# A change to a kernel

A Trainium2 kernel in raw Bass. Each change is traced through the code before it is run; then its result is given, and at the end why.

## The inputs

From the reference program:

~~~python
kernel_name = 'mk_adj_resnorm_d2_adj_r2_83e2f4'
~~~

The reference program's inputs, by name, type and shape:

~~~text
x: float32 [16, 512, 384]
adj: float32 [16, 512, 512]
L0_gnn_wq: float32 [384, 384]
L0_gnn_bq: float32 [384]
L0_gnn_wk: float32 [384, 384]
L0_gnn_bk: float32 [384]
L0_gnn_wv: float32 [384, 384]
L0_gnn_bv: float32 [384]
L0_gnn_wo: float32 [384, 384]
L0_gnn_bo: float32 [384]
L0_gnn_w1: float32 [384, 1536]
L0_gnn_b1: float32 [1536]
L0_gnn_w2: float32 [1536, 384]
L0_gnn_b2: float32 [384]
L0_gnn_alpha1: float32 [384]
L0_gnn_gamma1: float32 [384]
L0_gnn_alpha2: float32 [384]
L0_gnn_gamma2: float32 [384]
L1_gnn_Wq: float32 [384, 384]
L1_gnn_Wk: float32 [384, 384]
L1_gnn_Wv: float32 [384, 384]
L1_gnn_bv: float32 [384]
L1_gnn_Wo: float32 [384, 384]
L1_gnn_bo: float32 [384]
~~~

## The kernel

This version passes the check below. Parts that the changes do not touch are left out, as marked.

~~~python
from contextlib import ExitStack
import concourse.bass as bass
from concourse import mybir
P = 128
ALU = mybir.AluOpType
ACT = mybir.ActivationFunctionType
AX = mybir.AxisListType
F32 = mybir.dt.float32
F32R = mybir.dt.float32r
RMS_EPS = 1e-6
LN_EPS = 1e-5
class Layer:
    def __init__(self, name, heads, dim, passes, adj_factor, rms, guard):
        self.name, self.H, self.dh, self.passes = name, heads, dim, passes
        self.adj_factor, self.rms, self.guard = adj_factor, rms, guard
        D = heads * dim
        self.rows = 2 * dim if passes == 2 else 4 * dim
        self.lo_at = 64 if dim > 32 else 32
        self.per_tile = 2 if dim > 32 else 4
        self.row_step = P // self.per_tile
        self.NT = heads // self.per_tile
        self.v_halves_added = passes == 2
        self.wo_pieces = [(h // self.per_tile, (h % self.per_tile) * self.row_step, dim, h * dim) for h in range(heads)]
        self.tile_dims = P // heads if passes == 2 else dim
        self.tile_heads = P // self.tile_dims
# ... lines 26 to 28 left out
        else:
            self.q_to = [(0, 0, 0), (0, 0, dim), (1, 0, 2 * dim), (1, 0, 3 * dim)]
            self.k_to = [(0, 1, 0), (1, 1, dim), (0, 1, 2 * dim), (1, 1, 3 * dim)]
        self.stacks = 1 + len({s for _, s, _ in self.k_to})
    def ctx_rows(self, head):
        row = (head % self.per_tile) * self.row_step
        return row, row + self.dh
def attention_layer(nc, L, x, adj, w, ident_d, out):
    B, N, D = x.shape
    H, dh, NT, M3, QT = L.H, L.dh, L.NT, D // P, N // P
# ... lines 39 to 52 stand in the diff
    with ExitStack() as ctx:
        def sb(name, shape, dt=F32):
            return ctx.enter_context(nc.sbuf_tensor(f"{L.name}_{name}", shape, dt))
        def sem(name):
            return ctx.enter_context(nc.semaphore(f"{L.name}_{name}"))
        wq_h, wk_h, wv_h = (sb(n, [P, M3, D], F32R) for n in ("wq_h", "wk_h", "wv_h"))
# ... lines 59 to 73 stand in the diff
            k_sum, head_mask = sb("k_sum", [P, M3]), sb("head_mask", [P, L.tile_heads])
# ... lines 75 to 87 stand in the diff
        spread, rstd = sb("spread", [P, QT]), sb("rstd", [P, QT])
        ring = ctx.enter_context(nc.psum_tensor(f"{L.name}_ring", [P, RING, N], F32))
        pt_ps = ctx.enter_context(nc.psum_tensor(f"{L.name}_pt_ps", [P, 2, QT, HALF * P], F32))
        pv_ps = ctx.enter_context(nc.psum_tensor(f"{L.name}_pv_ps", [P, N], F32))
        const_in, consts_set, w_hi, w_lo, bias_set = (sem(n) for n in ("const_in", "consts_set", "w_hi", "w_lo", "bias_set"))
        norm_begun, sum_begun = sem("norm_begun"), sem("sum_begun")
        x_loaded, adj_loaded, x_kept = sem("x_loaded"), sem("adj_loaded"), sem("x_kept")
        bank_full = sem("bank_full")
        xt_hi, xt_lo = sem("xt_hi"), sem("xt_lo")
        qk_hi, qk_lo = sem("qk_hi"), sem("qk_lo")
        q_copied, k_copied = sem("q_copied"), sem("k_copied")
        v_sum, v_hi, v_lo = sem("v_sum"), sem("v_hi"), sem("v_lo")
        k_summed, k_sum_hi, k_sum_split, score_sums, adj_summed, sums_tested = (
            sem(n) for n in ("k_summed", "k_sum_hi", "k_sum_split", "score_sums", "adj_summed", "sums_tested"))
        s_ready, p_exp, keep_ready, inv_ready, p_norm = (sem(n) for n in ("s_ready", "p_exp", "keep_ready", "inv_ready", "p_norm"))
        pt_full, pt_hi, pt_lo = sem("pt_full"), sem("pt_hi"), sem("pt_lo")
        pv_full, ctx_part, ctx_done = sem("pv_full"), sem("ctx_part"), sem("ctx_done")
        ctx_hi, ctx_lo_done = sem("ctx_hi"), sem("ctx_lo_done")
        y_bias, y_res, y_stat, spread_made, rstd_ready, y_scaled, y_ready, y_stored = (
            sem(n) for n in ("y_bias", "y_res", "y_stat", "spread_made", "rstd_ready", "y_scaled", "y_ready", "y_stored"))
        block = ctx.enter_context(nc.Block())
# ... lines 109 to 115 stand in the diff
        n_const = 3 + len(L.wo_pieces) + 3 + (4 if L.rms else 0) + (1 if L.guard else 0)
        halves = [("wq", wq_h, wq_l), ("wk", wk_h, wk_l), ("wv", wv_h, wv_l), ("wo", wo_h, wo_l)]
        x_t = x.rearrange("b (t p) d -> b p t d", p=P)
# ... lines 119 to 121 left out
        def _(sp):
            sp.wait_ge(consts_set, 1)
            for name in ("wq", "wk", "wv"):
# ... lines 125 to 131 stand in the diff
                sp.dma_start(head_mask[:], w["head_mask"]).then_inc(const_in, 16)
            if L.rms:
                sp.dma_start(bq[:], w["bq"]).then_inc(const_in, 16)
                sp.dma_start(bk[:], w["bk"]).then_inc(const_in, 16)
                sp.dma_start(al_row[:], w["alpha"]).then_inc(const_in, 16)
                sp.dma_start(ga_row[:], w["gamma"]).then_inc(const_in, 16)
# ... lines 138 to 144 stand in the diff
                        if L.tile_heads == H:
                            heads, d = slice(0, H), m * L.tile_dims
                        else:
                            heads, d = slice(m * L.tile_heads, (m + 1) * L.tile_heads), 0
                        for half, s, top in to:
# ... lines 150 to 168 stand in the diff
            batch(B - 1, False, True)
            sp.wait_ge(y_ready, B * QT)
            sp.dma_start(out_t[B - 1], y[:]).then_inc(y_stored, 16)
# ... lines 172 to 184 stand in the diff
            def batch(i, first):
                if not first:
                    pow_of(i - 1)
                for h in range(H):
                    for u in range(2):
                        pool.wait_ge(inv_ready, i * (2 * H) + (2 * h + u + 1))
                        if L.guard:
                            pool.wait_ge(keep_ready, i * (2 * H) + (2 * h + u + 1))
                        pool.sem_inc(norm_begun, 1)
                        for t in (2 * u, 2 * u + 1):
                            place = probs[:, (QT * h + t) % PR]
                            pool.tensor_scalar(out=place, in0=place,
                                               scalar1=row_inv[:, h % 2, t:t + 1],
                                               scalar2=row_keep[:, h % 2, t:t + 1] if L.guard else 1.0,
                                               op0=ALU.mult, op1=ALU.mult).then_inc(p_norm, 1)
                    if h == H // 2:
                        pool.wait_ge(x_kept, i * 16 + 16)
                        for t in range(QT):
                            pool.tensor_tensor(out=y[:, t], in0=y[:, t], in1=bo_row[:], op=ALU.add).then_inc(y_bias, 1)
# ... lines 204 to 206 left out
            pow_of(B - 1)
        def split_by_act(act):
            act.wait_ge(const_in, 16 * n_const)
            for name, hi, lo in halves:
                act.activation(hi[:], raw[name], ACT.Copy, scale=q_scale if name == "wq" else 1.0).then_inc(w_hi, 1)
        @block.scalar
        def _(act):
            split_by_act(act)
# ... lines 215 to 243 stand in the diff
                    if k >= PR:
                        act.wait_ge(pt_full, i * (2 * H) + ((k - PR) // 2 + 1))
                    act.activation(probs[:, k % PR], neg_s[:, k % NR], ACT.Exp, scale=-1.0,
                                   bias=neg_max[:, h % 2, t:t + 1],
                                   accum_out=row_sum[:, h % 2, t:t + 1]).then_inc(p_exp, 1)
                def pt_half(h, u):
                    act.wait_ge(pt_full, i * (2 * H) + (2 * h + u + 1))
                    if h:
                        act.wait_ge(pv_full, i * (2 * H) + (2 * h + u - 1))
# ... lines 253 to 260 stand in the diff
                    if 1 <= s <= H:
                        pt_half(s - 1, 0)
                    if s < H:
# ... lines 264 to 286 stand in the diff
                dve.wait_ge(w_hi, k + 1)
                dve.scalar_tensor_tensor(out=lo[:], in0=raw[name], scalar=q_scale if name == "wq" else 1.0,
# ... lines 289 to 294 stand in the diff
                    dve.tensor_scalar(out=spread[:], in0=mean_var[:, :, 1], scalar1=1.0 / D, scalar2=RMS_EPS,
                                      op0=ALU.mult, op1=ALU.add).then_inc(spread_made, 1)
                    dve.wait_ge(rstd_ready, i + 1)
                    for t in range(QT):
                        dve.scalar_tensor_tensor(out=y[:, t], in0=y[:, t], scalar=rstd[:, t:t + 1], in1=al_row[:],
                                                 op0=ALU.mult, op1=ALU.mult).then_inc(y_scaled, 1)
                    for t in range(QT):
                        dve.wait_ge(y_scaled, i * QT + (t + 1))
                        dve.tensor_tensor(out=y[:, t], in0=y[:, t], in1=ga_row[:], op=ALU.add).then_inc(y_ready, 1)
                else:
                    for t in range(QT):
                        dve.wait_ge(y_res, i * QT + (QT + t + 1))
                        dve.bn_stats(stat[:, t], y[:, t]).then_inc(y_stat, 1)
                    for t in range(QT):
                        dve.wait_ge(y_stat, i * QT + (t + 1))
                        dve.sem_inc(sum_begun, 1)
                        dve.bn_aggr(mean_var[:, t], stat[:, t]).then_inc(y_scaled, 1)
                    dve.wait_ge(y_scaled, i * QT + QT)
                    dve.tensor_scalar(out=spread[:], in0=mean_var[:, :, 1], scalar1=LN_EPS, scalar2=None,
                                      op0=ALU.add).then_inc(spread_made, 1)
                    dve.wait_ge(rstd_ready, i + 1)
# ... lines 316 to 350 stand in the diff
                    if t:
# ... lines 352 to 370 stand in the diff
                        dve.wait_ge(p_exp, i * (QT * H) + (k - NR + 1))
                    if L.guard and h >= 2:
                        dve.wait_ge(keep_ready, i * (2 * H) + (2 * (h - 2) + t // 2 + 1))
                    dve.sem_inc(sum_begun, 1)
                    dve.tensor_tensor_reduce(out=neg_s[:, k % NR], in0=ring[:, n % RING], in1=adj_sb[:, t],
                                             scale=-L.adj_factor, scalar=3.0e38, op0=ALU.add, op1=ALU.min,
                                             accum_out=neg_max[:, h % 2, t:t + 1]).then_inc(s_ready, 1)
                def inverses(h, u):
                    two = slice(2 * u, 2 * u + 2)
                    dve.wait_ge(p_exp, i * (QT * H) + (QT * h + 2 * u + 2))
                    if L.guard:
                        if h == 0 and u == 0:
                            dve.wait_ge(sums_tested, i * QT + QT)
                        dve.scalar_tensor_tensor(out=row_keep[:, h % 2, two], in0=neg_max[:, h % 2, two], scalar=0.0,
                                                 in1=sum_nonzero[:, two, h], op0=ALU.not_equal,
                                                 op1=ALU.max).then_inc(keep_ready, 1)
                    dve.reciprocal(row_inv[:, h % 2, two], row_sum[:, h % 2, two]).then_inc(inv_ready, 1)
                def pt_half(h, u):
                    cols = slice(u * HALF * P, (u + 1) * HALF * P)
                    dve.wait_ge(pt_hi, i * (2 * H) + (2 * h + u + 1))
                    dve.tensor_tensor(out=pt_l[:, :, cols], in0=pt_ps[:, u], in1=pt_h[:, :, cols],
# ... lines 392 to 402 stand in the diff
                        sum_scores(s + 1, 0)
                    if s + 1 < H:
                        sum_scores(s + 1, 1)
                    if 1 <= s <= H:
                        pt_half(s - 1, 0)
                    if s < H:
                        inverses(s, 0)
# ... lines 410 to 417 stand in the diff
                        pt_half(s - 1, 1)
                    if s + 1 < H:
# ... lines 420 to 505 stand in the diff
                        if not L.v_halves_added:
                            pe.matmul(to, v_hl[:, t, h, dh:2 * dh], pt_h[:, t, cols], start=False, stop=False)
                        last = pe.matmul(to, hi, pt_l[:, t, cols], start=False, stop=(t == QT - 1))
                    last.then_inc(pv_full, 1)
                def transposed(h, u):
# ... lines 511 to 513 left out
                    for c in range(QT):
                        for k in range(HALF):
                            last = pe.transpose(pt_ps[:, u, c, k * P:(k + 1) * P],
# ... lines 517 to 524 left out
                for s in range(H + 2):
# ... lines 526 to 530 left out
                        weigh(s - 2, 1)
                    if s + 1 < H:
# ... lines 533 to 553 stand in the diff
    M3, QT = D // P, N // P
    RING = 4
    LAG = 2
    R = M3 + FT
    with ExitStack() as ctx:
        def sb(name, shape, dt=F32):
            return ctx.enter_context(nc.sbuf_tensor(f"ff_{name}", shape, dt))
        def sem(name):
            return ctx.enter_context(nc.semaphore(f"ff_{name}"))
# ... lines 563 to 569 left out
        at_h, at_l = sb("at_h", [P, M3, N], F32R), sb("at_l", [P, M3, N], F32R)
# ... lines 571 to 575 left out
        ring = ctx.enter_context(nc.psum_tensor("ff_ring", [P, RING, N], F32))
        sums = ctx.enter_context(nc.psum_tensor("ff_sums", [P, QT, N], F32))
        const_in, consts_set, w_hi, w_lo = (sem(n) for n in ("const_in", "consts_set", "w_hi", "w_lo"))
        a_loaded, a_kept, x_loaded, x_gamma = (sem(n) for n in ("a_loaded", "a_kept", "x_loaded", "x_gamma"))
        bank_full, xt_hi, xt_lo, h_lin, h_mul, h_hi, h_lo = (
            sem(n) for n in ("bank_full", "xt_hi", "xt_lo", "h_lin", "h_mul", "h_hi", "h_lo"))
        down_done, sums_full = sem("down_done"), sem("sums_full")
        y_sum, y_res, y_square, y_scaled, y_mixed, y_stat, y_aggr, spread_made, rstd_ready, y_ready, y_stored = (
# ... lines 584 to 595 left out
            def batch(i, first, last):
                if not first:
                    sp.wait_ge(y_res, i * QT)
                sp.wait_ge(a_loaded, i * 16 + 16)
                sp.dma_start(a_res[:], a_in[:]).then_inc(a_kept, 16)
                if not last:
                    sp.wait_ge(bank_full, i * R + M3)
                    sp.wait_ge(a_kept, i * 16 + 16)
                    sp.dma_start(a_in[:], a_t[i + 1]).then_inc(a_loaded, 16)
                if not first:
                    sp.wait_ge(y_mixed, i * QT)
                sp.dma_start(x_res[:], x_t[i]).then_inc(x_loaded, 16)
                if not first:
                    sp.wait_ge(y_ready, i * QT)
                    sp.dma_start(out_t[i - 1], y[:]).then_inc(y_stored, 16)
# ... lines 611 to 652 left out
            def batch(i, first, last):
                for f in range(FT + 1):
                    if f < FT:
                        n = M3 + f
                        act.wait_ge(bank_full, i * R + (n + 1))
                        act.activation(tanh[:, f % 2], ring[:, n % RING], ACT.Tanh, scale=0.5, bias=b1_half[:, f:f + 1])
                        act.activation(lin[:, f % 2], ring[:, n % RING], ACT.Identity,
                                       bias=b1[:, f:f + 1]).then_inc(h_lin, 1)
                    if f:
                        g = f - 1
                        act.wait_ge(h_mul, i * FT + (g + 1))
                        if g >= 3:
                            act.wait_ge(down_done, i * (FT - 1) + (g - 2))
                        elif not first and g < 2:
                            act.wait_ge(down_done, i * (FT - 1) + (g - 1))
                        elif not first:
                            act.wait_ge(sums_full, i * QT)
                        act.activation(hid_h[:, g % 3], act_f[:, g % 2], ACT.Copy).then_inc(h_hi, 1)
                    if f == 3 and not first:
                        squares_of(i - 1)
                if not last:
                    x_transposed(i + 1)
# ... lines 675 to 733 left out
            def batch(i, first, second, last):
                for f in range(FT + 1):
                    if f < FT:
                        dve.wait_ge(h_lin, i * FT + (f + 1))
                        if f >= 2 or not first:
                            dve.wait_ge(h_lo, i * FT + (f - 1))
                        dve.scalar_tensor_tensor(out=act_f[:, f % 2], in0=tanh[:, f % 2], scalar=1.0, in1=lin[:, f % 2],
                                                 op0=ALU.add, op1=ALU.mult).then_inc(h_mul, 1)
                    if f:
                        g = f - 1
                        dve.wait_ge(h_hi, i * FT + (g + 1))
                        dve.tensor_tensor(out=hid_l[:, g % 3], in0=act_f[:, g % 2], in1=hid_h[:, g % 3],
                                          op=ALU.subtract).then_inc(h_lo, 1)
                    if not first and f < FT:
                        finish_part(i - 1, f, second)
                if not last:
                    x_transposed(i + 1)
                if not first:
                    finish_part(i - 1, FT, second)
                for t in range(QT):
                    if not first:
                        dve.wait_ge(y_res, i * QT - (QT - 1) + t)
                    dve.wait_ge(sums_full, i * QT + (t + 1))
                    dve.tensor_tensor(out=total[:, t], in0=sums[:, t, 0:D], in1=b2_row[:], op=ALU.add).then_inc(y_sum, 1)
# ... lines 758 to 817 left out
def build(nc, a, out, B, N, D):
# ... lines 819 to 827 left out
    attention_layer(nc, Layer("a1", 12, 32, 1, 2.0, False, True), x2, a["adj"],
                    dict({k: a[f"L1_gnn_{n}"] for k, n in (("wq", "Wq"), ("wk", "Wk"), ("wv", "Wv"), ("wo", "Wo"),
                                                           ("bv", "bv"), ("bo", "bo"))}, head_mask=a["head_mask"]),
                    a["ident"], out)
# ... lines 832 to 838 stand in the diff
    import numpy as _np
    import concourse.bacc as _bacc
# ... lines 841 to 843 left out
    inputs = dict(inputs, ident=_np.eye(P, dtype=_np.float32),
                  head_mask=_np.tile(_np.eye(4, dtype=_np.float32), (32, 1)))
    arrays, args = {}, {}
    for name, v in inputs.items():
        v = _np.asarray(v)
        if name in ROWS:
            v = _np.broadcast_to(v, (P, v.shape[0]))
        elif name in TRANSPOSED:
            v = v.T
        if name in BY_DIMENSION:
            v = _np.moveaxis(v.reshape(*v.shape[:-1], 8, 3, 16), -3, -1).reshape(v.shape)
        if name in BY_DIMENSION_1:
# ... lines 856 to 861 stand in the diff
    B, N, D = inputs["x"].shape
    out = nc.dram_tensor("out_0_dram", (B, N, D), _mybir.dt.float32, kind="ExternalOutput").ap()
    build(nc, args, out, B, N, D)
    r = _run(nc, [arrays], core_ids=[0])
    return r.results[0]["out_0_dram"]
~~~

## The check

Each version is built for the chip and then run in the instruction-level simulator with its race detector on. The run must end, and the outputs must be finite and agree with the reference within bounds. A version can fail by a data race, a semaphore race, a deadlock, NaN or inf, wrong values, a read of memory that it has not written, or a refusal by the build. The simulator fills memory that was never written with NaN and refuses most reads of bytes that still belong to an earlier tile.

## Change 1, to the kernel above

~~~diff
--- before.py
+++ after.py
@@ -39,14 +39,21 @@
     SCALE = (float(dh) ** -0.5) if L.rms else (float(D) ** -0.5)
     q_scale = SCALE / L.adj_factor
     HALF = QT // 2
-    XT, QK, VV, SS = 0, M3, M3 + 2 * M3, M3 + 2 * M3 + QT
-    OO = SS + QT * H
+    SS, XT = 0, QT * H
+    QK = XT + M3
+    VV = QK + 2 * M3
+    ZZ = VV + QT
+    OO = ZZ + (1 if L.guard else 0)
     R = OO + QT
+    AHEAD = OO - XT
     RING = 3
-    def prior(n):
-        if n >= RING:
-            return n - RING
-        return max(m for m in range(R) if m % RING == n) - R
+    def uses(i, n, last=False):
+        if isinstance(i, int) and i < 0:
+            return QT + (n - XT + 1)
+        return i * R + (R - XT) + n + 1 - (AHEAD if last and n >= XT else 0)
+    def prior(n, last):
+        here = [m for m in range(n) if m % RING == n % RING and not (last and XT <= m < OO)]
+        return here[-1] if here else max(m for m in range(R) if m % RING == n % RING) - R
     n_copies = [16 * len(to) for to in (L.q_to, L.k_to)]
     PR = 6
     NR = 5
@@ -59,15 +66,18 @@
         wq_l, wk_l, wv_l = (sb(n, [P, M3, D], F32R) for n in ("wq_l", "wk_l", "wv_l"))
         wo_h, wo_l = sb("wo_h", [P, NT, D], F32R), sb("wo_l", [P, NT, D], F32R)
         bq, bk = sb("bq", [P, M3]), sb("bk", [P, M3])
-        bv_row, bo_row = sb("bv_row", [P, D]), sb("bo_row", [P, D])
+        bo_row = sb("bo_row", [P, D])
+        bv_row = None if L.rms else sb("bv_row", [P, D])
+        bv_col = sb("bv_col", [dh, H]) if L.rms else None
         al_row, ga_row = (sb("al_row", [P, D]), sb("ga_row", [P, D])) if L.rms else (None, None)
         ident = sb("ident", [P, P])
         minus_half = sb("minus_half", [P, QT])
         adj_sb = sb("adj", [P, QT, N])
         x_in = sb("x_in", [P, QT, D])
-        at_h, at_l = sb("at_h", [P, 4, N], F32R), sb("at_l", [P, 4, N], F32R)
-        ctx_f = sb("ctx_f", [P, 4, N])
-        q_places = 2 if L.guard else 1
+        at_h, at_l = sb("at_h", [P, M3, N], F32R), sb("at_l", [P, M3, N], F32R)
+        ct_h, ct_l = sb("ct_h", [P, NT, N], F32R), sb("ct_l", [P, NT, N], F32R)
+        ctx_f = sb("ctx_f", [P, 2, N])
+        q_places = 3 if L.guard else 1
         q_half = sb("q_half", [P, q_places, 2, N], F32R)
         k_half = sb("k_half", [P, 2, N], F32R)
         if L.guard:
@@ -75,13 +85,12 @@
             k_sum_h, k_sum_l = (sb(n, [P, M3, L.tile_heads], F32R) for n in ("k_sum_h", "k_sum_l"))
             adj_sum, sum_nonzero = sb("adj_sum", [P, QT]), sb("sum_nonzero", [P, QT, H])
         stack = sb("stack", [P, L.stacks, H, N], F32R)
-        v_f = sb("v_f", [P, 2, D])
-        v_hl = sb("v_hl", [P, QT, H, 2 * L.lo_at], F32R)
+        v_f = None if L.rms else sb("v_f", [P, 2, D])
+        v_hl = sb("v_hl", [P, QT, H, L.lo_at + dh], F32R)
         probs = sb("probs", [P, PR, N])
         neg_s = sb("neg_s", [P, NR, N])
         neg_max, row_sum, row_inv, row_keep = (sb(n, [P, 2, QT]) for n in ("neg_max", "row_sum", "row_inv", "row_keep"))
         pt_h, pt_l = sb("pt_h", [P, QT, N], F32R), sb("pt_l", [P, QT, N], F32R)
-        ctx_lo = sb("ctx_lo", [dh, N])
         y = sb("y", [P, QT, D])
         stat = sb("stat", [P, QT, 6])
         mean_var = sb("mean_var", [P, QT, 2])
@@ -109,7 +118,7 @@
         def staged(ap, tiles):
             return ap.rearrange("p a b -> p (a b)")[:, 0:tiles * D].rearrange("p (a b) -> p a b", a=tiles)
         raw = {"wq": staged(probs[:, 0:3], M3), "wk": staged(probs[:, 3:6], M3), "wv": staged(y[:], M3),
-               "wo": staged(ctx_f[:], NT)}
+               "wo": staged(neg_s[:], NT)}
         by_head = lambda ap: ap.rearrange("p (h d) -> p h d", h=H)
         v_his = [v_hl[:, t, :, 0:dh] for t in range(QT)]
         v_los = [v_hl[:, t, :, L.lo_at:L.lo_at + dh] for t in range(QT)]
@@ -125,7 +134,7 @@
                 sp.dma_start(raw[name], w[name].rearrange("(t p) n -> p t n", p=P)).then_inc(const_in, 16)
             for tile, row, n, r0 in L.wo_pieces:
                 sp.dma_start(raw["wo"][row:row + n, tile, :], w["wo"][r0:r0 + n, :]).then_inc(const_in, 16)
-            sp.dma_start(bv_row[:], w["bv"]).then_inc(const_in, 16)
+            sp.dma_start(bv_col[:] if L.rms else bv_row[:], w["bv"]).then_inc(const_in, 16)
             sp.dma_start(bo_row[:], w["bo"]).then_inc(const_in, 16)
             sp.dma_start(ident[:], ident_d).then_inc(const_in, 16)
             if L.guard:
@@ -138,7 +147,7 @@
             sp.dma_start(x_in[:], x_t[0]).then_inc(x_loaded, 16)
             sp.dma_start(adj_sb[:], adj_t[0]).then_inc(adj_loaded, 16)
             sp.wait_ge(w_lo, len(halves))
-            def batch(i, first, last):
+            def to_stacks(i):
                 for m in range(M3):
                     for which, (to, done) in enumerate(((L.q_to, q_copied), (L.k_to, k_copied))):
                         sp.wait_ge(qk_lo, i * (2 * M3) + (2 * m + which + 1))
@@ -150,19 +159,19 @@
                             sp.dma_start(stack[top + d:top + d + L.tile_dims, s, heads, :].bitcast(F32),
                                          (k_half[:, half] if which else q_half[:, m % q_places, half]).bitcast(F32)
                                          ).then_inc(done, 16)
+            def batch(i, first, last):
                 if not first:
                     sp.wait_ge(y_ready, i * QT)
                     sp.dma_start(out_t[i - 1], y[:]).then_inc(y_stored, 16)
-                sp.wait_ge(x_loaded, i * 16 + 16)
-                if not first:
                     sp.wait_ge(y_stored, i * 16)
                 sp.dma_start(y[:], x_in[:]).then_inc(x_kept, 16)
                 if not last:
-                    sp.wait_ge(bank_full, i * R + M3)
                     sp.wait_ge(x_kept, i * 16 + 16)
                     sp.dma_start(x_in[:], x_t[i + 1]).then_inc(x_loaded, 16)
                     sp.wait_ge(s_ready, i * (QT * H) + QT * H)
                     sp.dma_start(adj_sb[:], adj_t[i + 1]).then_inc(adj_loaded, 16)
+                    to_stacks(i + 1)
+            to_stacks(0)
             batch(0, True, False)
             with sp.Fori(1, B - 1) as i:
                 batch(i, False, False)
@@ -172,13 +181,14 @@
             sp.wait_ge(y_stored, B * 16)
         @block.gpsimd
         def _(pool):
+            pool.memset(neg_s[:], 0.0).then_inc(consts_set, 1)
             pool.memset(ctx_f[:], 0.0).then_inc(consts_set, 1)
             pool.memset(v_hl[:].bitcast(F32), 0.0).then_inc(consts_set, 1)
             pool.memset(minus_half[:], -0.5).then_inc(consts_set, 1)
             if not L.rms:
                 pool.memset(bq[:], 0.0).then_inc(consts_set, 1)
                 pool.memset(bk[:], 0.0).then_inc(consts_set, 1)
-            pool.wait_ge(consts_set, 3 if L.rms else 5)
+            pool.wait_ge(consts_set, 4 if L.rms else 6)
             def pow_of(i):
                 pool.wait_ge(spread_made, i + 1)
                 pool.tensor_tensor(out=rstd[:], in0=spread[:], in1=minus_half[:], op=ALU.pow).then_inc(rstd_ready, 1)
@@ -215,29 +225,33 @@
             if L.rms:
                 act.activation(bq[:], bq[:], ACT.Copy, scale=q_scale).then_inc(bias_set, 1)
                 act.wait_ge(bias_set, 1)
-            with act.Fori(0, B) as i:
+            def x_tiles(i):
                 for d in range(M3):
-                    act.wait_ge(bank_full, i * R + (XT + d + 1))
+                    act.wait_ge(bank_full, uses(i - 1, XT + d))
                     act.activation(at_h[:, d], ring[:, (XT + d) % RING], ACT.Copy).then_inc(xt_hi, 1)
-                for m in range(M3):
-                    for which, (bias, to, done) in enumerate(((bq, L.q_to, q_copied), (bk, L.k_to, k_copied))):
-                        n = QK + 2 * m + which
-                        act.wait_ge(bank_full, i * R + (n + 1))
-                        places = 1 if which else q_places
-                        if m >= places:
-                            act.wait_ge(done, i * (M3 * n_copies[which]) + (m - places + 1) * n_copies[which])
-                        if L.guard and not which and m >= places:
-                            act.wait_ge(score_sums, i * M3 + (m - places + 1))
-                        act.activation(k_half[:, 0] if which else q_half[:, m % q_places, 0], ring[:, n % RING], ACT.Identity,
-                                       bias=bias[:, m:m + 1]).then_inc(qk_hi, 1)
+            def qk_tiles(i, m):
+                for which, (bias, to, done) in enumerate(((bq, L.q_to, q_copied), (bk, L.k_to, k_copied))):
+                    n = QK + 2 * m + which
+                    act.wait_ge(bank_full, uses(i - 1, n))
+                    places = 1 if which else q_places
+                    if m >= places:
+                        act.wait_ge(done, i * (M3 * n_copies[which]) + (m - places + 1) * n_copies[which])
+                    act.activation(k_half[:, 0] if which else q_half[:, m % q_places, 0], ring[:, n % RING],
+                                   ACT.Identity, bias=bias[:, m:m + 1]).then_inc(qk_hi, 1)
+            def v_tiles(i):
                 for t in range(QT):
-                    act.wait_ge(v_sum, i * QT + (t + 1))
-                    act.activation(v_his[t], by_head(v_f[:, t % 2]), ACT.Copy).then_inc(v_hi, 1)
+                    if L.rms:
+                        act.wait_ge(bank_full, uses(i - 1, VV + t))
+                        act.activation(v_his[t], by_head(ring[:, (VV + t) % RING, 0:D]), ACT.Copy).then_inc(v_hi, 1)
+                    else:
+                        act.wait_ge(v_sum, i * QT + (t + 1))
+                        act.activation(v_his[t], by_head(v_f[:, t % 2]), ACT.Copy).then_inc(v_hi, 1)
                 if L.guard:
                     act.wait_ge(adj_loaded, i * 16 + 16)
                     for t in range(QT):
                         act.activation(probs[:, t], adj_sb[:, t], ACT.Copy,
                                        accum_out=adj_sum[:, t:t + 1]).then_inc(adj_summed, 1)
+            def batch(i, last):
                 def exp_of(h, t):
                     k = QT * h + t
                     act.wait_ge(s_ready, i * (QT * H) + (k + 1))
@@ -253,8 +267,10 @@
                     act.activation(pt_h[:, :, u * HALF * P:(u + 1) * HALF * P], pt_ps[:, u], ACT.Copy).then_inc(pt_hi, 1)
                 def ctx_tile(c):
                     act.wait_ge(ctx_done, i * H + (c + 1) * L.per_tile)
-                    act.activation(at_h[:, c], ctx_f[:, c], ACT.Copy).then_inc(ctx_hi, 1)
+                    act.activation(ct_h[:, c], ctx_f[:, c % 2], ACT.Copy).then_inc(ctx_hi, 1)
                 for s in range(H + 2):
+                    if s == H - 1 and not last:
+                        x_tiles(i + 1)
                     if s < H:
                         exp_of(s, 0)
                         exp_of(s, 1)
@@ -264,23 +280,35 @@
                         exp_of(s, 2)
                     if s >= 2:
                         act.wait_ge(pv_full, i * (2 * H) + 2 * (s - 1))
-                        if L.v_halves_added:
-                            act.activation(ctx_lo[:], pv_ps[L.lo_at:L.lo_at + dh], ACT.Copy).then_inc(ctx_part, 1)
-                        else:
-                            act.activation(ctx_f[slice(*L.ctx_rows(s - 2)), (s - 2) // L.per_tile], pv_ps[0:dh],
-                                           ACT.Copy).then_inc(ctx_done, 1)
+                        c, in_tile = divmod(s - 2, L.per_tile)
+                        if in_tile == 0 and c != 1:
+                            act.wait_ge(ctx_lo_done, i * NT + (NT + max(c - 1, 0)))
+                        part = L.lo_at if L.v_halves_added else 0
+                        act.activation(ctx_f[slice(*L.ctx_rows(s - 2)), c % 2], pv_ps[part:part + dh],
+                                       ACT.Copy).then_inc(ctx_part if L.v_halves_added else ctx_done, 1)
                     if 1 <= s <= H:
                         pt_half(s - 1, 1)
                     if s < H:
                         exp_of(s, 3)
                     if s >= 3 and (s - 2) % L.per_tile == 0:
                         ctx_tile((s - 2) // L.per_tile - 1)
+                    if s >= H - 1 and not last:
+                        qk_tiles(i + 1, s - (H - 1))
                 ctx_tile(NT - 1)
+                if not last:
+                    v_tiles(i + 1)
                 if L.rms:
                     for t in range(QT):
                         act.wait_ge(y_res, i * QT + (QT + t + 1))
                         act.activation(probs[:, t, 0:D], y[:, t], ACT.Square,
                                        accum_out=mean_var[:, t, 1:2]).then_inc(y_stat, 1)
+            x_tiles(0)
+            for m in range(M3):
+                qk_tiles(0, m)
+            v_tiles(0)
+            with act.Fori(0, B - 1) as i:
+                batch(i, False)
+            batch(B - 1, True)
         @block.vector
         def _(dve):
             for k, (name, hi, lo) in enumerate(halves):
@@ -289,6 +317,7 @@
                                          in1=hi[:], op0=ALU.mult, op1=ALU.subtract).then_inc(w_lo, 1)
             dve.wait_ge(w_lo, 4)
             dve.sem_inc(y_res, QT)
+            dve.sem_inc(ctx_lo_done, NT)
             def finish(i):
                 if L.rms:
                     dve.wait_ge(y_stat, i * QT + QT)
@@ -316,35 +345,42 @@
                     for t in range(QT):
                         dve.tensor_scalar(out=y[:, t], in0=y[:, t], scalar1=mean_var[:, t, 0:1],
                                           scalar2=rstd[:, t:t + 1], op0=ALU.subtract, op1=ALU.mult).then_inc(y_ready, 1)
-            def batch(i, first):
+            def x_tiles(i):
                 for d in range(M3):
                     dve.wait_ge(xt_hi, i * M3 + (d + 1))
                     dve.tensor_tensor(out=at_l[:, d], in0=ring[:, (XT + d) % RING], in1=at_h[:, d],
                                       op=ALU.subtract).then_inc(xt_lo, 1)
-                for m in range(M3):
-                    for which, (bias, to, done) in enumerate(((bq, L.q_to, q_copied), (bk, L.k_to, k_copied))):
-                        n = QK + 2 * m + which
-                        dve.wait_ge(qk_hi, i * (2 * M3) + (2 * m + which + 1))
-                        if L.guard and which:
-                            dve.tensor_reduce(out=k_sum[:, m:m + 1], in_=ring[:, n % RING], axis=AX.X,
-                                              op=ALU.add).then_inc(k_summed, 1)
-                        half = k_half if which else q_half[:, m % q_places]
-                        dve.scalar_tensor_tensor(out=half[:, 1], in0=ring[:, n % RING],
-                                                 scalar=bias[:, m:m + 1], in1=half[:, 0],
-                                                 op0=ALU.add, op1=ALU.subtract).then_inc(qk_lo, 1)
-                        if L.guard and which:
-                            dve.wait_ge(k_summed, i * M3 + (m + 1))
-                            dve.tensor_scalar(out=k_sum_h[:, m], in0=head_mask[:], scalar1=k_sum[:, m:m + 1],
-                                              scalar2=None, op0=ALU.mult).then_inc(k_sum_hi, 1)
-                            dve.wait_ge(k_sum_hi, i * M3 + (m + 1))
-                            dve.scalar_tensor_tensor(out=k_sum_l[:, m], in0=head_mask[:], scalar=k_sum[:, m:m + 1],
-                                                     in1=k_sum_h[:, m], op0=ALU.mult,
-                                                     op1=ALU.subtract).then_inc(k_sum_split, 1)
+            def qk_tiles(i, m):
+                for which, bias in enumerate((bq, bk)):
+                    n = QK + 2 * m + which
+                    dve.wait_ge(qk_hi, i * (2 * M3) + (2 * m + which + 1))
+                    if L.guard and which:
+                        dve.tensor_reduce(out=k_sum[:, m:m + 1], in_=ring[:, n % RING], axis=AX.X,
+                                          op=ALU.add).then_inc(k_summed, 1)
+                    half = k_half if which else q_half[:, m % q_places]
+                    dve.scalar_tensor_tensor(out=half[:, 1], in0=ring[:, n % RING],
+                                             scalar=bias[:, m:m + 1], in1=half[:, 0],
+                                             op0=ALU.add, op1=ALU.subtract).then_inc(qk_lo, 1)
+                    if L.guard and which:
+                        dve.wait_ge(k_summed, i * M3 + (m + 1))
+                        dve.tensor_scalar(out=k_sum_h[:, m], in0=head_mask[:], scalar1=k_sum[:, m:m + 1],
+                                          scalar2=None, op0=ALU.mult).then_inc(k_sum_hi, 1)
+                        dve.wait_ge(k_sum_hi, i * M3 + (m + 1))
+                        dve.scalar_tensor_tensor(out=k_sum_l[:, m], in0=head_mask[:], scalar=k_sum[:, m:m + 1],
+                                                 in1=k_sum_h[:, m], op0=ALU.mult,
+                                                 op1=ALU.subtract).then_inc(k_sum_split, 1)
+            def v_tiles(i, first):
+                if L.rms:
+                    for t in range(QT):
+                        dve.wait_ge(v_hi, i * QT + (t + 1))
+                        dve.tensor_tensor(out=v_los[t], in0=by_head(ring[:, (VV + t) % RING, 0:D]),
+                                          in1=v_his[t], op=ALU.subtract).then_inc(v_lo, 1)
+                    return
                 for t in range(QT + 1):
                     if t < QT:
                         n = VV + t
-                        dve.wait_ge(bank_full, i * R + (n + 1))
-                        if t >= 2:
+                        dve.wait_ge(bank_full, uses(i - 1, n))
+                        if t >= 2 or not first:
                             dve.wait_ge(v_lo, i * QT + (t - 1))
                         dve.tensor_tensor(out=v_f[:, t % 2], in0=ring[:, n % RING, 0:D], in1=bv_row[:],
                                           op=ALU.add).then_inc(v_sum, 1)
@@ -352,19 +388,19 @@
                         dve.wait_ge(v_hi, i * QT + t)
                         dve.tensor_tensor(out=v_los[t - 1], in0=by_head(v_f[:, (t - 1) % 2]),
                                           in1=v_his[t - 1], op=ALU.subtract).then_inc(v_lo, 1)
-                if L.guard:
-                    dve.wait_ge(score_sums, i * M3 + M3)
-                    for t in range(QT):
-                        dve.wait_ge(adj_summed, i * QT + (t + 1))
-                        dve.tensor_scalar(out=sum_nonzero[:, t], in0=pv_ps[:, t * H:(t + 1) * H],
-                                          scalar1=adj_sum[:, t:t + 1], scalar2=0.0, op0=ALU.add,
-                                          op1=ALU.not_equal).then_inc(sums_tested, 1)
+                dve.wait_ge(bank_full, uses(i - 1, ZZ))
                 if not first:
-                    finish(i - 1)
+                    dve.wait_ge(keep_ready, i * (2 * H))
+                for t in range(QT):
+                    dve.wait_ge(adj_summed, i * QT + (t + 1))
+                    dve.tensor_scalar(out=sum_nonzero[:, t], in0=ring[:, ZZ % RING, t * H:(t + 1) * H],
+                                      scalar1=adj_sum[:, t:t + 1], scalar2=0.0, op0=ALU.add,
+                                      op1=ALU.not_equal).then_inc(sums_tested, 1)
+            def batch(i, first, last):
                 def sum_scores(h, t):
                     k = QT * h + t
                     n = SS + k
-                    dve.wait_ge(bank_full, i * R + (n + 1))
+                    dve.wait_ge(bank_full, uses(i, n))
                     if k == 0:
                         dve.wait_ge(adj_loaded, i * 16 + 16)
                     if k >= NR:
@@ -392,11 +428,15 @@
                                       op=ALU.subtract).then_inc(pt_lo, 1)
                 def ctx_tile(c):
                     dve.wait_ge(ctx_hi, i * NT + (c + 1))
-                    dve.tensor_tensor(out=at_l[:, c], in0=ctx_f[:, c], in1=at_h[:, c],
+                    dve.tensor_tensor(out=ct_l[:, c], in0=ctx_f[:, c % 2], in1=ct_h[:, c],
                                       op=ALU.subtract).then_inc(ctx_lo_done, 1)
                 for t in range(QT):
                     sum_scores(0, t)
+                if not first:
+                    finish(i - 1)
                 for s in range(H + 2):
+                    if s == H - 1 and not last:
+                        x_tiles(i + 1)
                     if 1 <= s <= H:
                         inverses(s - 1, 1)
                     if s + 1 < H:
@@ -410,8 +450,9 @@
                     if s >= 2 and L.v_halves_added:
                         g = s - 2
                         dve.wait_ge(ctx_part, i * H + (g + 1))
-                        dve.tensor_tensor(out=ctx_f[slice(*L.ctx_rows(g)), g // L.per_tile], in0=pv_ps[0:dh],
-                                          in1=ctx_lo[:], op=ALU.add).then_inc(ctx_done, 1)
+                        rows = ctx_f[slice(*L.ctx_rows(g)), g // L.per_tile % 2]
+                        dve.scalar_tensor_tensor(out=rows, in0=pv_ps[0:dh], scalar=bv_col[:, g:g + 1], in1=rows,
+                                                 op0=ALU.add, op1=ALU.add).then_inc(ctx_done, 1)
                     if s + 1 < H:
                         sum_scores(s + 1, 2)
                     if 1 <= s <= H:
@@ -420,86 +461,95 @@
                         sum_scores(s + 1, 3)
                     if s >= 3 and (s - 2) % L.per_tile == 0:
                         ctx_tile((s - 2) // L.per_tile - 1)
+                    if s >= H - 1 and not last:
+                        qk_tiles(i + 1, s - (H - 1))
                 ctx_tile(NT - 1)
+                if not last:
+                    v_tiles(i + 1, False)
                 dve.wait_ge(y_bias, i * QT + QT)
                 for t in range(QT):
                     n = OO + t
-                    dve.wait_ge(bank_full, i * R + (n + 1))
+                    dve.wait_ge(bank_full, uses(i, n, last))
                     dve.tensor_tensor(out=y[:, t], in0=ring[:, n % RING, 0:D], in1=y[:, t],
                                       op=ALU.add).then_inc(y_res, 1)
-            batch(0, True)
-            with dve.Fori(1, B) as i:
-                batch(i, False)
+            x_tiles(0)
+            for m in range(M3):
+                qk_tiles(0, m)
+            v_tiles(0, True)
+            batch(0, True, False)
+            with dve.Fori(1, B - 1) as i:
+                batch(i, False, False)
+            batch(B - 1, False, True)
             finish(B - 1)
         @block.tensor
         def _(pe):
             pe.wait_ge(w_lo, 4)
-            pe.wait_ge(consts_set, 3 if L.rms else 5)
-            with pe.Fori(0, B) as i:
-                def claim(n):
-                    m = prior(n)
-                    if m < 0:
-                        pe.wait_ge(y_res, i * QT + (m + R - OO + 1))
-                    else:
-                        start, done, each = [u for u in ((XT, xt_lo, M3), (QK, qk_lo, 2 * M3), (VV, v_sum, QT),
-                                                         (SS, s_ready, QT * H), (OO, y_res, QT)) if u[0] <= m][-1]
-                        pe.wait_ge(done, i * each + (m - start + 1 + (QT if done is y_res else 0)))
+            pe.wait_ge(consts_set, 4 if L.rms else 6)
+            stages = ((SS, s_ready, QT * H, 0), (XT, xt_lo, M3, 1), (QK, qk_lo, 2 * M3, 1),
+                      (VV, v_lo if L.rms else v_sum, QT, 1), (ZZ, sums_tested, QT, 1), (OO, y_res, QT, 1))
+            def claim(i, n, before=False, last=False):
+                m = prior(n, last)
+                if before and m < XT:
                     return ring[:, n % RING]
+                turn, m = (i, m) if m >= 0 else (i - 1, m + R)
+                start, done, each, ahead = [u for u in stages if u[0] <= m][-1]
+                if done is sums_tested:
+                    m = start + QT - 1
+                pe.wait_ge(done, turn * each + (ahead * each + m - start + 1))
+                return ring[:, n % RING]
+            def x_tiles(i, before=False):
                 pe.wait_ge(x_loaded, i * 16 + 16)
                 for d in range(M3):
-                    bank = claim(XT + d)
+                    bank = claim(i - 1, XT + d, before)
                     for t in range(QT):
                         last = pe.transpose(bank[:, t * P:(t + 1) * P], x_in[:, t, d * P:(d + 1) * P], ident[:])
                     last.then_inc(bank_full, 1)
-                def sum_of_scores(m):
-                    pe.wait_ge(k_sum_split, i * M3 + (m + 1))
-                    for t in range(QT):
-                        at = t * H + m * L.tile_heads
-                        to, toks = pv_ps[:, at:at + L.tile_heads], slice(t * P, (t + 1) * P)
-                        for k, (half, sums) in enumerate(((0, k_sum_h), (0, k_sum_l), (1, k_sum_h), (1, k_sum_l))):
-                            last = pe.matmul(to, q_half[:, m % q_places, half, toks], sums[:, m],
-                                             start=(k == 0), stop=(k == 3))
-                    last.then_inc(score_sums, 1)
-                for m in range(M3):
-                    for which, (w_h_, w_l_) in enumerate(((wq_h, wq_l), (wk_h, wk_l))):
-                        n = QK + 2 * m + which
-                        bank = claim(n)
-                        for d in range(M3):
-                            if m == 0 and which == 0:
-                                pe.wait_ge(xt_lo, i * M3 + (d + 1))
-                            cols = slice(m * P, (m + 1) * P)
-                            pe.matmul(bank, w_h_[:, d, cols], at_h[:, d], start=(d == 0), stop=False)
-                            pe.matmul(bank, w_h_[:, d, cols], at_l[:, d], start=False, stop=False)
-                            last = pe.matmul(bank, w_l_[:, d, cols], at_h[:, d], start=False, stop=(d == M3 - 1))
-                        last.then_inc(bank_full, 1)
-                    if L.guard and m:
-                        sum_of_scores(m - 1)
+            def qk_tiles(i, m, before=False):
+                for which, (w_h_, w_l_) in enumerate(((wq_h, wq_l), (wk_h, wk_l))):
+                    bank = claim(i - 1, QK + 2 * m + which, before)
+                    for d in range(M3):
+                        if m == 0 and which == 0:
+                            pe.wait_ge(xt_lo, i * M3 + (d + 1))
+                        cols = slice(m * P, (m + 1) * P)
+                        pe.matmul(bank, w_h_[:, d, cols], at_h[:, d], start=(d == 0), stop=False)
+                        pe.matmul(bank, w_h_[:, d, cols], at_l[:, d], start=False, stop=False)
+                        last = pe.matmul(bank, w_l_[:, d, cols], at_h[:, d], start=False, stop=(d == M3 - 1))
+                    last.then_inc(bank_full, 1)
+            def v_tiles(i, before=False):
                 for t in range(QT):
-                    bank = claim(VV + t)[:, 0:D]
+                    bank = claim(i - 1, VV + t, before)[:, 0:D]
                     toks = slice(t * P, (t + 1) * P)
                     for d in range(M3):
                         pe.matmul(bank, at_h[:, d, toks], wv_h[:, d], start=(d == 0), stop=False)
                         pe.matmul(bank, at_h[:, d, toks], wv_l[:, d], start=False, stop=False)
                         last = pe.matmul(bank, at_l[:, d, toks], wv_h[:, d], start=False, stop=(d == M3 - 1))
                     last.then_inc(bank_full, 1)
-                    if L.guard and t == 0:
-                        sum_of_scores(M3 - 1)
+                if L.guard:
+                    bank = claim(i - 1, ZZ, before)
+                    pe.wait_ge(k_sum_split, i * M3 + M3)
+                    for m in range(M3):
+                        for t in range(QT):
+                            at = t * H + m * L.tile_heads
+                            to, toks = bank[:, at:at + L.tile_heads], slice(t * P, (t + 1) * P)
+                            for k, (half, sums) in enumerate(((0, k_sum_h), (0, k_sum_l), (1, k_sum_h), (1, k_sum_l))):
+                                last = pe.matmul(to, q_half[:, m % q_places, half, toks], sums[:, m],
+                                                 start=(k == 0), stop=(k == 3))
+                    last.then_inc(bank_full, 1)
+            def batch(i, last_batch):
                 def score(h, t):
-                    bank = claim(SS + QT * h + t)
+                    bank = claim(i, SS + QT * h + t)
                     for s in range(1, L.stacks):
                         last = pe.matmul(bank, stack[0:L.rows, 0, h, t * P:(t + 1) * P],
                                          stack[0:L.rows, s, h, :], start=(s == 1), stop=(s == L.stacks - 1))
                     last.then_inc(bank_full, 1)
                 def weigh(h, u):
                     pe.wait_ge(pt_lo, i * (2 * H) + (2 * h + u + 1))
-                    if L.guard and h == 0 and u == 0:
-                        pe.wait_ge(sums_tested, i * QT + QT)
                     if h and u == 0:
                         pe.wait_ge(ctx_done, i * H + h)
                     cols = slice(u * HALF * P, (u + 1) * HALF * P)
                     for t in range(QT):
                         if L.v_halves_added:
-                            to, hi = pv_ps[0:2 * L.lo_at, cols], v_hl[:, t, h, :]
+                            to, hi = pv_ps[0:L.lo_at + dh, cols], v_hl[:, t, h, :]
                         else:
                             to, hi = pv_ps[0:dh, cols], v_hl[:, t, h, 0:dh]
                         pe.matmul(to, hi, pt_h[:, t, cols], start=(t == 0), stop=False)
@@ -533,21 +583,35 @@
                         score(s + 1, 2)
                     if 1 <= s <= H:
                         transposed(s - 1, 1)
+                    if s >= H - 1 and not last_batch:
+                        qk_tiles(i + 1, s - (H - 1))
                     if s + 1 < H:
                         score(s + 1, 3)
                     if 1 <= s <= H:
                         weigh(s - 1, 0)
                     if s + 2 < H:
                         score(s + 2, 0)
-                pe.wait_ge(ctx_lo_done, i * NT + NT)
+                    if s == H - 2 and not last_batch:
+                        x_tiles(i + 1)
+                if not last_batch:
+                    v_tiles(i + 1)
+                pe.wait_ge(ctx_lo_done, i * NT + 2 * NT)
                 for t in range(QT):
-                    bank = claim(OO + t)[:, 0:D]
+                    bank = claim(i, OO + t, last=last_batch)[:, 0:D]
                     toks = slice(t * P, (t + 1) * P)
                     for c in range(NT):
-                        pe.matmul(bank, at_h[:, c, toks], wo_h[:, c], start=(c == 0), stop=False)
-                        pe.matmul(bank, at_h[:, c, toks], wo_l[:, c], start=False, stop=False)
-                        last = pe.matmul(bank, at_l[:, c, toks], wo_h[:, c], start=False, stop=(c == NT - 1))
+                        pe.matmul(bank, ct_h[:, c, toks], wo_h[:, c], start=(c == 0), stop=False)
+                        pe.matmul(bank, ct_h[:, c, toks], wo_l[:, c], start=False, stop=False)
+                        last = pe.matmul(bank, ct_l[:, c, toks], wo_h[:, c], start=False, stop=(c == NT - 1))
                     last.then_inc(bank_full, 1)
+            pe.sem_inc(bank_full, QT)
+            x_tiles(0, True)
+            for m in range(M3):
+                qk_tiles(0, m, True)
+            v_tiles(0, True)
+            with pe.Fori(0, B - 1) as i:
+                batch(i, False)
+            batch(B - 1, True)
 def feed_forward_layer(nc, a, x, w, ident_d, out):
     B, N, D = a.shape
     FT = w["w1"].shape[1] // P
@@ -832,7 +896,7 @@
 COLUMNS = ("L0_gnn_bq", "L0_gnn_bk", "L0_gnn_b1")
 BY_DIMENSION = ("L0_gnn_wq", "L0_gnn_bq", "L0_gnn_wk", "L0_gnn_bk")
 BY_DIMENSION_1 = ("L1_gnn_Wq", "L1_gnn_Wk")
-ROWS = ("L0_gnn_bv", "L0_gnn_bo", "L0_gnn_b2", "L0_gnn_alpha1", "L0_gnn_gamma1", "L0_gnn_alpha2",
+ROWS = ("L0_gnn_bo", "L0_gnn_b2", "L0_gnn_alpha1", "L0_gnn_gamma1", "L0_gnn_alpha2",
         "L0_gnn_gamma2", "L1_gnn_bv", "L1_gnn_bo")
 TRANSPOSED = ("L1_gnn_Wq", "L1_gnn_Wk", "L1_gnn_Wv", "L1_gnn_Wo")
 def kernel(**inputs):
@@ -856,6 +920,8 @@
             v = v.reshape(-1, 3, 4, 32).swapaxes(-2, -1).reshape(v.shape)
         if name in COLUMNS:
             v = v.reshape(-1, P).T
+        if name == "L0_gnn_bv":
+            v = v.reshape(8, -1).T
         v = _np.ascontiguousarray(v)
         arrays[f"in_{name}_dram"] = v
         args[name] = nc.dram_tensor(f"in_{name}_dram", v.shape, _mybir.dt.from_np(v.dtype), kind="ExternalInput").ap()
~~~

### Trace

1. Hunks in order.
 - Constants: stage order becomes SS, XT, QK, VV, ZZ, OO; `uses` is added and `prior` is redefined.
 - SBUF: `ct_h`, `ct_l`, `bv_col` are added; `ctx_f` has 2 tiles; `q_places` is 3; `v_hl` is narrower; `ctx_lo` is gone.
 - Staging: raw `wo` moves to `neg_s`.
 - SP: `to_stacks` is split off and runs one batch ahead; two waits are dropped.
 - Pool: one more memset, so `consts_set` reaches 4 or 6.
 - ACT: `x_tiles`, `qk_tiles`, `v_tiles` for batch i+1 run inside batch i; `ctx_f` gets the pv part.
 - DVE: the same split; sums are read from ring position ZZ; `bv_col` is added per head; `ctx_lo_done` starts at NT.
 - PE: a new `claim`, a prologue, `sem_inc(bank_full, QT)`, and the `sums_tested` wait in `weigh` is removed.
 - Host: `L0_gnn_bv` becomes columns.

2. Numbers, with D = 384 and N = 512 (M3 = 3, QT = 4). Layer a1 has H = 12, so SS = 0, XT = 48, QK = 51, VV = 57, ZZ = 61, OO = 62, R = 66. The first layer, from the host reshape by 8 and 48, has H = 8, so XT = 32, QK = 35, VV = 41, OO = 45, R = 49.

3. `bank_full` counts. Before batch 0 there are QT + (OO - XT) = R - XT increments: 18 for a1. Score n in batch 0 needs 18 + n + 1, which `uses(0, n)` gives. In the prologue `uses(-1, n)` is 4 + (n - XT + 1), after the initial 4. PE issues `x_tiles` at s == H-2, after `score(H-1, 3)`, then QK at s = H-1, H, H+1, then VV, ZZ, OO, so increments come in index order. The last batch skips 14, and `AHEAD` subtracts 14 for OO. Counts agree.

4. Space in a1, in bytes per partition: q/k/v weights 27648, wo 9216, bo and bv 3072, ident 512, adj 8192, x_in 6144, at 12288, ct 12288, ctx_f 4096, q_half 12288, k_half 4096, stack 2×12×2048 = 49152, v_hl 12288, v_f 3072, probs 12288, neg_s 10240, pt 16384, y 6144. That is 209408; the small tiles add roughly 700, giving about 210.1 thousand against about 212,800. It fits narrowly. PSUM stays at 3 + 4 + 1 banks.

5. `wo` staging: `staged(neg_s[:], NT)` needs at most 4×384 = 1536 elements of 2560. Its memset is the first Pool instruction and SP waits `consts_set` 1. Scores write `neg_s` only after DVE passes `dve.wait_ge(w_lo, 4)`. This closes.

6. The dropped `x_loaded` wait before `sp.dma_start(y[:], x_in[:])`: `to_stacks(i)` comes earlier on SP and waits `qk_lo` of batch i. That follows the PE transposes, which waited on `x_loaded`. The later overwrite of `x_in` waits `x_kept`, and the transposes are finished by the same chain. Closed.

7. `ctx_f` with two slots: c = 0 waits `ctx_lo_done` ≥ i·NT + NT, the initial NT plus all earlier batches; c = 1 is covered by that; c = 2 waits one more, and c = 3 two more. Slot c-2 is free each time. The last projection waits i·NT + 2·NT. Closed.

8. Legality of `scalar_tensor_tensor(out=rows, in0=pv_ps[0:dh], scalar=bv_col[:, g:g + 1], in1=rows, ...)`: in0 is in PSUM, and in1 starts at SBUF partition 64 for odd heads while `bv_col` starts at 0. The Trainium skill's Vector engine page says the compiler back end refuses differing SBUF start partitions in this instruction, pointer scalar included. The printed text does not show whether this check's build runs that back end. It remains a possible refusal. It is not the page's hang case, since only one tensor input lies in SBUF.

9. Cross-batch reuse. `q_half` for i+1 is rewritten after `bank_full` of QK in i+1, which PE issues after ZZ of i. `v_hl` is rewritten after VV matmuls that follow the last `weigh`. `probs[:, 0:4]` is rewritten by the adjacency sums after ACT has waited for every `pt_full` in `pt_half`. All close.

10. Ring claims in steady state: score n = 1 of a1 has `prior(1)` = 64 - 66 = -2, hence turn i-1 and m = 64, in stage OO. The wait is `y_res` ≥ (i-1)·4 + 4 + 3 = 4i + 3. For i ≥ 1 the OO use of batch i-1 follows ZZ in the same bank, and its own claim waited for `sums_tested`. With the initial QT, does 4i + 3 mean that OO position 2 of batch i-1 was read? Yes, since that read brings the count to 4 + 4(i-1) + 3. Closed for i ≥ 1.

11. What of batch 0? No OO of batch -1 exists, so the banks hold prologue tiles. In a1, VV = 57..60 fall in banks 0, 1, 2, 0, and ZZ = 61 in bank 1. `score(0, 1)` is n = 1, bank 1. Its claim is `y_res` ≥ -4 + 4 + 3 = 3. `dve.sem_inc(y_res, QT)` raised it to 4 at the start of DVE, before any prologue tile. The claim therefore does not wait for the DVE read of ZZ.

12. Is there another edge? The reader is `dve.tensor_scalar(out=sum_nonzero[:, t], in0=ring[:, ZZ % RING, ...])`, signalling `sums_tested`. Among the printed PE lines only `claim` can wait on that semaphore, and with m = 64 it chooses `y_res`. The old `pe.wait_ge(sums_tested, ...)` in `weigh` is deleted, and stood after the first scores anyway. Completion of the copies to `stack` depends on `qk_lo`, which DVE issues before the ZZ reads. PE's own queue order puts the score after the ZZ matmuls, but not after the DVE reader. Lines 517 to 524, just before the loop, are left out. They are unchanged, and a `v_lo` wait there would not cover `sums_tested`, which DVE issues later.

13. The same hole covers V tiles. In the first layer scores 0, 1, 2 have priors 48, 46, 47, all OO, satisfied by the initial 4. Banks 0, 1, 2 then hold V tiles 42, 43, 44, read by ACT for `v_hi` and by DVE for `v_lo`. No printed line orders scores behind those reads. The old layout had `prior(13)` = 10, a V position, so the old claim did wait.

14. Weighing: in batch 0 PE writes ring banks that DVE, and in the V case also ACT, may still be reading, with no semaphore between. The Trainium skill's PSUM page calls two engines on one bank and quadrant at once a collision. The missing edge holds on every schedule in a happens-before sense, in both layers. Wrong values would be its consequence and rank below it. The `bv_col` partition mismatch of step 8 would come first if the build enforces it, but that is uncertain. The forecast is a data race on the ring at the first scores.

Verdict before the run: it fails with a data race (chance of passing: 12 in 100).

### Result

The version failed with a data race.

~~~text
PsumBankConflict: PSUM bank conflict (core 0): PE WRITE(a0_ring) and the earlier Activation READ(a0_ring) both use PSUM bank 0, partitions 0-31, and nothing orders them: the earlier instruction is Activation instruction #16 and engine PE is only synchronized with Activation instructions through #15.
Prior Instruction I-437 : ACT Activation wait:S[a0_bank_full]>=15 out=[dt.float32r@a0_v_hl_set+896:[[3584, 128], [112, 8], [1, 48]]] in=[dt.float32@a0_ring_set:[[1536, 128], [1, 384]], 0, 1, 0] func=ActivationFunctionType.Copy  update:S[a0_v_hi]++1
Current Instruction I-2178 :  PE Matmult wait:S[a0_y_res]>=R[PE_tmp_2175] out=[dt.float32@a0_ring_set:[[1536, 128], [1, 512]]] in=[dt.float32r@a0_stack_set+4096:[[12288, 96], [1, 512]], dt.float32r@a0_stack_set:[[12288, 96], [1, 128]]] start_tensor_calc=True stop_tensor_calc=False tile_size=(128, 128) tile_position=(0, 0) 
~~~

## Trying a fix

Step 13 found it. PE's `a0_y_res` wait precedes score 0 in bank 0; `a0_bank_full` >= 15 identifies V tile 42, read by ACT #16. A repair must order PE's first scores after all prologue readers, including step 12's `sums_tested` reader in a1.

~~~diff
--- before.py
+++ after.py
@@ -610,4 +610,5 @@
                 qk_tiles(0, m, True)
             v_tiles(0, True)
+            pe.wait_ge(sums_tested if L.guard else v_lo, QT)
             with pe.Fori(0, B - 1) as i:
                 batch(i, False)
~~~

In a0, `v_lo` at 4 follows every ACT and DVE read of the V tiles. In a1, `sums_tested` at 4 follows the V reads through `v_sum` and `v_hi`, and the ZZ reads directly. All producers run in the prologue, so the wait adds no cycle, and it changes no count and no space. Later batches already wait for real OO readers. Remaining risks are the left-out PE lines and a second fault hidden in a1 or in steady state. Chance of passing: 82 in 100.

The patched version failed with a data race.

~~~text
RaceCondition: Single-core race (core 0)
WRITE(a0_probs) without proper synchronization with prior op WRITE(a0_probs) which is Activation instruction #92, but this WRITE is only synchronized with Activation instructions through #91.
Prior Instruction I-801 : ACT Activation wait:S[a0_y_res]>=R[Activation_tmp_653] out=[dt.float32@a0_probs_set:[[3072, 128], [1, 384]], dt.float32@a0_mean_var_set+1:[[8, 128], [1, 1]]] in=[dt.float32@a0_y_set:[[1536, 128], [1, 384]], 0, 1, 0] func=ActivationFunctionType.Square  update:S[a0_y_stat]++1
Current Instruction I-452 : ACT Activation wait:S[a0_s_ready]>=R[Activation_tmp_449] out=[dt.float32@a0_probs_set:[[3072, 128], [1, 512]], dt.float32@a0_row_sum_set:[[8, 128], [1, 1]]] in=[dt.float32@a0_neg_s_set:[[2560, 128], [1, 512]], dt.float32@a0_neg_max_set:[[8, 128], [1, 1]], -1, 0] func=ActivationFunctionType.Exp  update:S[a0_p_exp]++1
~~~

### A second try, on top of the first

The first race is gone; another now shows in a later batch of a0. ACT's Square in batch i, Activation #92, writes `probs[:, 0, 0:D]` and increments `a0_y_stat`. In batch i+1, the Exp for k = 0 rewrites `probs[:, 0]` after waiting only for `a0_s_ready`; it knows ACT through #91. Before the change, DVE ran `finish(i - 1)`, which waits `y_stat` i·QT + QT, before the scores, so `s_ready` carried that completion. The change puts all four `sum_scores(0, t)` before `finish(i - 1)`. Places 0 to 3 have the same slip. ACT itself must wait for its four Squares. Moving `finish` back would undo the overlap. In a1, DVE's `adj_summed` waits precede its scores, so that use of `probs` is ordered.

~~~diff
--- before.py
+++ after.py
@@ -303,4 +303,5 @@
                         act.activation(probs[:, t, 0:D], y[:, t], ACT.Square,
                                        accum_out=mean_var[:, t, 1:2]).then_inc(y_stat, 1)
+                    act.wait_ge(y_stat, i * QT + QT)
             x_tiles(0)
             for m in range(M3):
~~~

Each batch adds exactly four `y_stat` increments, all from ACT, and the new wait follows them, so the count is reached without any other engine. Every Exp of the next batch then comes after the four Squares. No space or increment changes. The other same-engine rewrites recounted in `ctx_f`, `ct_h`, `v_hl`, `q_half` and `row_sum` have semaphore chains. The risk left is a later fault in a1, whose run has not been reached, or in left-out lines. Chance of passing: 80 in 100.

The patched version passed the check.

The patched version passed in the simulator and was not run on a chip. Both edges order the reported pairs and keep the batch overlap. The second orders two writes of one in-order engine, and no run shows that a chip needs it; the first failure never reached a1, and no run tested its `sums_tested` choice alone. The patch makes PE's first score and ACT's first exp wait for all four tiles or squares; waits per bank or place would order less. "`finish(i - 1)`, which waits `y_stat` i·QT + QT" is off by a batch: that call waits i·QT.

## Why change 1 failed

The deciding rule is that two engines' accesses to one PSUM bank in the same 32-partition quadrant must be ordered. The Trainium skill's PSUM page says the chip does not arbitrate such a collision and raises an error, so a chip is harmed whenever the two overlap, and also when PE's write lands before the read of the V tile; not run. Before the change the stages V and scores stood in this order inside one batch, so the claim of a score's bank waited on `v_sum`, after DVE's read. The initial credit stands for an output stage that never ran.

The second fault has its own rule: the race detector wants completion, not only issue order, between two compute writes of one engine other than PE to the same bytes. That completion used to reach ACT through DVE, whose `finish` of the earlier batch stood before the scores. What a chip does with this second pair was not run.

The trace in hindsight. The forecast was right. Step 13 decided it, and steps 10 and 11 supplied the arithmetic. Step 9 passes over a0's `ACT.Square` writes to `probs`; the second run reported exactly that rewrite, and the patched version orders it with `y_stat`.

Step 12 left the unseen lines before the loop open; the first message settles the a0 pair. The a1 pair on bank 1 stays likely, since no run reported it; the patched version orders it with `sums_tested`.

Step 8 left a refusal by the compiler back end open. The failing version was built and simulated without that refusal, and the patches do not touch the start partitions.

To carry over. When a ring's stages are rotated so that some tiles run in a prologue, evaluate each first-trip claim and check that its pre-incremented semaphore really covers the last prologue reader of that PSUM bank. When a step is moved past others, check which completions its waits used to pass on to other engines.
